# A change to a kernel

A Trainium2 kernel in Tile. Each change is traced through the code before it is run; then its result is given, and at the end why.

## The inputs

From the reference program:

~~~python
kernel_name = 'mk_cond_seq_d1_seqx_r2_a43de0'
~~~

The reference program's inputs, by name, type and shape:

~~~text
x: float32 [16, 512, 512]
cond_1024: float32 [16, 512]
mask_BxSxSx11_ik0: int32 [16, 512, 512, 11]
L0_cond_W_self: float32 [512, 1024]
L0_cond_b_self: float32 [512]
L0_cond_w_bias: float32 [11]
L0_cond_b_bias: float32 []
L0_cond_Wq: float32 [2, 512, 512]
L0_cond_bq: float32 [2, 512]
L0_cond_Wk: float32 [2, 512, 512]
L0_cond_bk: float32 [2, 512]
L0_cond_Wout: float32 [2, 16, 32, 512]
L0_cond_bout: float32 [2, 512]
~~~

## The kernel

This version passes the check below.

~~~python
from contextlib import ExitStack
import concourse.bass as bass
import concourse.tile as tile
from concourse import mybir
from concourse._compat import with_exitstack
F32 = mybir.dt.float32
I32 = mybir.dt.int32
AF = mybir.ActivationFunctionType
ALU = mybir.AluOpType
AX = mybir.AxisListType
P = 128
NEG = -9000000000000000.0
@with_exitstack
def gat_kernel(
    ctx: ExitStack,
    tc: tile.TileContext,
    xT,
    xn,
    xkvT,
    qT,
    adj,
    wsT,
    b_self,
    b_row,
    w_bias,
    b_bias,
    wq,
    bq,
    wkT,
    bk,
    woT,
    bout,
    out,
):
    nc = tc.nc
    B, F, N = xT.shape
    NG, L = adj.shape[3], adj.shape[4]
    H, DH = 16, 32
    C = F // P
    HL = P // DH
    NT = N // P
    BM = B * NG
    S = 2 * NG
    W = H * S
    R = P // 2
    SCALE = float(1.0 / DH**0.5)
    PSUM = bass.MemoryType.PSUM
    DRAM = bass.MemoryType.DRAM
    const = ctx.enter_context(tc.tile_pool(name="const", bufs=1))
    dram = ctx.enter_context(tc.tile_pool(name="dram", bufs=1, space=DRAM))
    load = ctx.enter_context(tc.tile_pool(name="load", bufs=2))
    sfp = ctx.enter_context(tc.tile_pool(name="sfp", bufs=3))
    msk = ctx.enter_context(tc.tile_pool(name="msk", bufs=2))
    ps_s = ctx.enter_context(tc.tile_pool(name="ps_s", bufs=2, space=PSUM))
    ps_acc = ctx.enter_context(tc.tile_pool(name="ps_acc", bufs=4, space=PSUM))
    ws_v = const.tile([P, C, F], F32, name="ws_v")
    qw = const.tile([P, C, B], F32, name="qw")
    bo = const.tile([P, C], F32, name="bo")
    wb_sb = const.tile([P, L], F32, name="wb_sb")
    bb_sb = const.tile([P, 1], F32, name="bb_sb")
    kvn = const.tile([P, C, BM], F32, name="kvn")
    g0 = const.tile([P, C, W], F32, name="g0")
    zero = const.tile([32, P], F32, name="zero")
    cq_d = dram.tile([B, H, 2, NG], F32, name="cq_d")
    vw_d = dram.tile([2, BM, F], F32, name="vw_d")
    bd_d = dram.tile([B, 32, HL, 2, C, DH], F32, name="bd_d")
    g_d = dram.tile([C * C, P, B - 2, W // C], F32, name="g_d")
    g1_d = dram.tile([C * C, P, W // C], F32, name="g1_d")
    nz_d = dram.tile([B, N], F32, name="nz_d")
    xs, xns, rss, adjs, nzs, sfs, cqs, gs, vds = {}, {}, {}, {}, {}, {}, {}, {}, {}
    adds, fulls, wts, outs, held, sf_ps, conds, prods = {}, {}, {}, [], [None], {}, {}, {}
    def load_x(b):
        xs[b] = load.tile([P, C, N], F32, tag="x", name=f"x{b}", bufs=4)
        nc.sync.dma_start(xs[b], xT[b].rearrange("(c p) n -> p c n", p=P))
    def load_xn(b, h):
        t = xns[b, h] = load.tile([P, 2, F], F32, tag="xn", name=f"xn{b}_{h}")
        nc.sync.dma_start(t, xn[b].rearrange("(p j) f -> p j f", j=4)[:, 2 * h : 2 * h + 2])
    def load_adj(b, h):
        t = adjs[b, h] = load.tile([P, 2, S * L], I32, tag="adj", name=f"adj{b}_{h}", bufs=3)
        nc.sync.dma_start(
            t, adj[b, h * 2 * P : (h + 1) * 2 * P].rearrange("(t p) d m l -> p t (d m l)", p=P)
        )
    def load_cq(b):
        cqs[b] = load.tile([P, H // 2, S], F32, tag="cq", name=f"cq{b}")
        for a in range(2):
            nc.sync.dma_start(
                cqs[b][bass.ts(a, R)].rearrange("p h m -> p (h m)"),
                cq_d[b : b + 1, bass.ts(a, H // 2)].rearrange("b h d m -> b (h d m)").partition_broadcast(R),
            )
    def load_keys(b):
        gs[b] = gp.tile([P, C, W], F32, tag="g", name=f"g{b}")
        src = g1_d if b == 1 else g_d[:, :, b - 2]
        nc.sync.dma_start(gs[b].rearrange("p c (a w) -> p (c a) w", a=C), src.rearrange("x p w -> p x w"))
    def load_values(b):
        vds[b] = gp.tile([P, HL, 2, C, DH], F32, tag="vd", name=f"vd{b}", bufs=1)
        for q in range(4):
            nc.sync.dma_start(vds[b][bass.ts(q, 32)], bd_d[b])
    bb = bd_d.rearrange("b r e i c g -> b r e i (c g)")
    def clear_blocks(zero):
        for e in range(HL):
            for i in range(2):
                j = (e * S) // 32 + i
                lo, hi = max(e * S, 32 * j) - 32 * j, min(e * S + S, 32 * j + 32) - 32 * j
                for a, z in ((0, lo), (hi, 32)):
                    if a < z:
                        nc.sync.dma_start(
                            bb[:, a:z, e, i].rearrange("b r w -> r b w"),
                            zero[: z - a].unsqueeze(1).to_broadcast([z - a, B, P]),
                        )
    def blocks():
        vv = vw_d.rearrange("d (b m) (e w) -> d b m e w", m=NG, e=HL)
        for e in range(HL):
            for i in range(2):
                j = (e * S) // 32 + i
                for d in range(2):
                    lo = max(e * S + d * NG, 32 * j)
                    hi = min(e * S + (d + 1) * NG, 32 * j + 32)
                    if lo < hi:
                        m, r = lo - e * S - d * NG, lo - 32 * j
                        nc.sync.dma_start(bb[:, r : r + hi - lo, e, i], vv[d, :, m : m + hi - lo, e])
    def row_sum(b, j):
        if j == 0:
            rss[b] = msk.tile([P, 4], F32, tag="rs", name=f"rs{b}")
        t = xns[b, j // 2]
        nc.scalar.activation(t[:, j % 2], t[:, j % 2], AF.Identity, accum_out=rss[b][:, j : j + 1])
    def row_mask(b, queue=nc.sync):
        t = msk.tile([P, 4], F32, tag="nz4", name=f"nz4_{b}")
        nc.vector.tensor_scalar(t, rss[b], 0.0, None, ALU.not_equal)
        queue.dma_start(nz_d[b].rearrange("(p j) -> p j", j=4), t)
    def load_nz(b, queue=nc.sync):
        nzs[b] = load.tile([P, N], F32, tag="nz", name=f"nz{b}")
        queue.dma_start(nzs[b], nz_d[b : b + 1].partition_broadcast(P))
    def row_sums(b):
        t = rss[b] = load.tile([P, 2, F], F32, tag="xn", name=f"rx{b}")[:, 0]
        nc.gpsimd.tensor_add(t, xs[b][:, 0], xs[b][:, 1])
        for k in range(2, C):
            nc.gpsimd.tensor_add(t, t, xs[b][:, k])
    def row_flags(b):
        ps = ps_acc.tile([P, 512], F32, tag="acc", name=f"ps_nz{b}")
        nc.tensor.matmul(ps[:, :N], ones, rss[b], start=True, stop=True)
        nzs[b] = load.tile([P, N], F32, tag="nz", name=f"nz{b}")
        nc.vector.tensor_scalar(nzs[b], ps[:, :N], 0.0, None, ALU.not_equal)
    def self_feat(b, f, h, parts=((0, range(C)), (1, range(C)))):
        lo, hi = max(NG, h * N // 2), (h + 1) * N // 2
        for i, ks in parts:
            if (i, ks[0]) == (0, 0):
                if (f, h) == (0, 0):
                    sfs[b] = sfp.tile([P, C, N], F32, tag="sf", name=f"sf{b}")
                    nc.scalar.copy(sfs[b][:, :, :NG], kvn[:, :, bass.ts(b, NG)])
                held[0] = ps_acc.tile([P, 512], F32, tag="acc", name=f"ps_sf{b}_{f}{h}")
            for k in ks:
                for a in range(2):
                    nc.tensor.matmul(
                        held[0][bass.ts(a, R), i * N // 2 : i * N // 2 + hi - lo],
                        ws_v[:, k, bass.ds((2 * f + i) * P + a * R, R)], xs[b][:, k, lo:hi],
                        start=(k == 0), stop=(k == C - 1),
                    )
            if (i, ks[-1]) == (1, C - 1):
                sf_ps[b, f, h] = held[0]
    def self_copy(b, f, h):
        lo, hi = max(NG, h * N // 2), (h + 1) * N // 2
        ps = sf_ps.pop((b, f, h))
        for i in range(2):
            nc.vector.scalar_tensor_tensor(
                sfs[b][:, 2 * f + i, lo:hi], nzs[b][:, lo:hi], qw[:, 2 * f + i, b : b + 1],
                ps[:, i * N // 2 : i * N // 2 + hi - lo], ALU.mult, ALU.add,
            )
    def mask_mul(b, h):
        a = adjs[b, h]
        p = prods[b, h] = msk.tile([P, 2 * S, L], F32, tag="prod", name=f"prod{b}_{h}", bufs=1)
        nc.scalar.copy(p.rearrange("p m l -> p (m l)"), a.rearrange("p t m -> p (t m)"))
        nc.gpsimd.tensor_mul(p, p, wb_sb.unsqueeze(1).to_broadcast([P, 2 * S, L]))
    def mask_count(b, h):
        a = adjs.pop((b, h))
        cond = conds[b, h] = msk.tile([P, 2 * S], F32, tag="cond", name=f"cond{b}_{h}")
        nc.vector.tensor_reduce(cond, a.rearrange("p t (m l) -> p (t m) l", l=L), AX.X, ALU.add)
        nc.vector.tensor_scalar(cond, cond, 0.0, NEG, ALU.is_le, ALU.mult)
    def mask_add(b, h):
        nm = 2 * S
        lb = msk.tile([P, nm], F32, tag="lb", name=f"lb{b}_{h}")
        nc.vector.tensor_reduce(lb, prods.pop((b, h)), AX.X, ALU.add)
        add = msk.tile([P, nm], F32, tag="add", name=f"add{b}_{h}")
        nc.vector.scalar_tensor_tensor(add, conds.pop((b, h)), bb_sb, lb, ALU.add, ALU.add)
        both = adds[b, h] = msk.tile([P, 2, 2, S], F32, tag="both", name=f"both{b}_{h}")
        for a in range(2):
            for g in range(2):
                nc.scalar.copy(
                    both[bass.ts(a, R), :, g], add[bass.ts(g, R)].rearrange("p (t m) -> p t m", t=2)
                )
    def full_add(b, nt):
        f = fulls[b, nt] = msk.tile([P, H * S], F32, tag="full", name=f"full{b}_{nt}").rearrange(
            "p (g h m) -> p g h m", g=2, m=S
        )
        shape = [P, 2, H // 2, S]
        nc.gpsimd.tensor_add(
            f, cqs[b].unsqueeze(1).to_broadcast(shape),
            adds[b, nt // 2][:, nt % 2].unsqueeze(2).to_broadcast(shape),
        )
    def scores(b, nt, g, ps):
        keys = gs[b].rearrange("p c (a w) -> p c a w", a=2)
        for k in range(C):
            for a in range(2):
                nc.tensor.matmul(
                    ps[bass.ts(a, R), g, : W // 2], sfs[b][:, k, bass.ds(nt * P + g * R, R)], keys[:, k, a],
                    start=(k == 0), stop=(k == C - 1),
                )
    full = [P, 2, H, NG]
    def weigh(b, nt, ps):
        pw = ps[:, :, : W // 2]
        p4 = pw.rearrange("p a (h m) -> p a h m", m=NG)
        nc.vector.tensor_add(pw, pw, fulls.pop((b, nt)).rearrange("p g h m -> p g (h m)"))
        mx = soft.tile([P, 2, H], F32, tag="mx", name=f"mx{b}_{nt}")
        nc.vector.tensor_reduce(mx, p4, AX.X, ALU.max)
        s = soft.tile(full, F32, tag="s", name=f"s{b}_{nt}", bufs=3)
        nc.vector.tensor_sub(s, p4, mx.unsqueeze(3).to_broadcast(full))
        return s
    def expo(s):
        sw = s.rearrange("p a h m -> p (a h m)")
        nc.scalar.activation(sw, sw, AF.Exp)
    def weigh_half(b, nt, ps, s, a):
        pw = ps[:, a, : W // 2]
        p3 = pw.rearrange("p (h m) -> p h m", m=NG)
        f = fulls[b, nt].rearrange("p g h m -> p g (h m)")[:, a]
        nc.vector.tensor_add(pw, pw, f)
        mx = soft.tile([P, H], F32, tag="mxh", name=f"mx{b}_{nt}{a}")
        nc.vector.tensor_reduce(mx, p3, AX.X, ALU.max)
        nc.vector.tensor_sub(s[:, a], p3, mx.unsqueeze(2).to_broadcast([P, H, NG]))
        nc.scalar.activation(s[:, a], s[:, a], AF.Exp)
    def turn_half(b, nt, s, a):
        sm = soft.tile([P, H], F32, tag="smh", name=f"sm{b}_{nt}{a}")
        nc.vector.tensor_reduce(sm, s[:, a], AX.X, ALU.add)
        nc.vector.reciprocal(sm, sm)
        nc.vector.tensor_mul(s[:, a], s[:, a], sm.unsqueeze(2).to_broadcast([P, H, NG]))
        nc.vector.transpose(
            wts[b][:, nt, bass.ts(a, W // 2)], s[:, a].rearrange("p h m -> p (h m)")
        )
    def normal(b, nt, s):
        sm = soft.tile([P, 2, H], F32, tag="sm", name=f"sm{b}_{nt}")
        nc.vector.tensor_reduce(sm, s, AX.X, ALU.add)
        nc.vector.reciprocal(sm, sm)
        nc.gpsimd.tensor_mul(s, s, sm.unsqueeze(3).to_broadcast(full))
    def turn(b, nt, s):
        if nt == 0:
            wts[b] = work.tile([P, NT, W], F32, tag="wt", name=f"wt{b}")
        nc.vector.transpose(wts[b][:, nt], s.rearrange("p a h m -> p (a h m)"))
    def attend(b, n, banks, tiles=slice(0, NT)):
        wt = wts[b][:, tiles].rearrange("p t (g w) -> p (t g) w", g=2)
        for i in range(2):
            for e in range(HL):
                j = n * HL * S // 32 + e * S // 32 + i
                for q in range(4):
                    r = bass.ts(q, 32)
                    nc.tensor.matmul(
                        banks[q][bass.ts(e, DH)].rearrange("p (t n) -> p t n", n=32),
                        vds[b][r, e, i, q // 2 * 2 + n], wt[r, :, bass.ts(j, 32)],
                        start=(i == 0), stop=(i == 1),
                    )
    def nodes(t, q):
        return t.rearrange("p c (t q n) -> p (c t) q n", q=2, n=32)[:, :, q]
    def finish(b, o, ns, banks):
        for q in range(4):
            c = bass.ds(q // 2 * 2 + ns[0], len(ns))
            nc.vector.tensor_add(
                nodes(o[:, c], q % 2), banks[q].rearrange("p (a n) -> p a n", n=32),
                nodes(sfs[b][:, c], q % 2),
            )
        for n in ns:
            for k in (n, n + 2):
                nc.scalar.activation(o[:, k], o[:, k], AF.Relu, bias=bo[:, k : k + 1])
    def residual(b, c, o):
        nc.gpsimd.tensor_add(o[:, c], o[:, c], xs[b][:, c])
        outs.append((b, c, o))
    def store():
        for b, c, o in outs:
            nc.sync.dma_start(out[b, bass.ts(c, P)], o[:, c])
        outs.clear()
    with tc.tile_pool(name="setup", bufs=1) as sp:
        wq_sb = sp.tile([P, 2, C, F], F32, name="wq_sb")
        wo_sb = sp.tile([P, 2, C, F], F32, name="wo_sb")
        khT = sp.tile([P, 2 * C, BM], F32, name="khT")
        kvT = sp.tile([P, C, BM], F32, name="kvT")
        q_sb = sp.tile([P, C, B], F32, name="q_sb")
        bs_sb = sp.tile([P, C], F32, name="bs_sb")
        bk_sb = sp.tile([P, 2, C], F32, name="bk_sb")
        bq_sb = sp.tile([P, 2, C], F32, name="bq_sb")
        bo_sb = sp.tile([P, 2, C], F32, name="bo_sb")
        bqw = sp.tile([P, 2, C], F32, name="bqw")
        bqbd = sp.tile([P, 2, C, DH], F32, name="bqbd")
        ones = sp.tile([P, P], F32, name="ones")
        br_sb = sp.tile([P, F], F32, name="br_sb")
        ws_q = load.tile([P, C, F], F32, tag="x", name="ws_q", bufs=4)
        wk_sb = [sfp.tile([P, C, F], F32, tag="sf", name=f"wk{d}") for d in range(2)]
        with tc.tile_pool(name="setup_k", bufs=1) as sk, tc.manual_schedule():
            xkv = sk.tile([P, C, BM], F32, name="xkv")
            nzk = sk.tile([P, BM], F32, name="nzk")
            rsk = sk.tile([P, BM], F32, name="rsk")
            nc.vector.memset(ones, 1.0)
            nc.vector.memset(bqbd, 0.0)
            nc.gpsimd.memset(zero, 0.0)
            warm = ps_acc.tile([P, 512], F32, tag="acc", name="ps_warm")
            for _ in range(8):
                nc.tensor.matmul(warm[:, :P], ones, ones, start=True, stop=True)
            def rows(sb, src):
                nc.sync.dma_start(sb, src.rearrange("(c p) f -> p c f", p=P))
            def kv_rows(k, n):
                rows(xkv[:, k : k + n], xkvT[k * P : (k + n) * P])
                rows(ws_v[:, k : k + n], wsT[k * P : (k + n) * P])
            kv_rows(0, 1)
            kv_rows(1, 1)
            kv_rows(2, 2)
            rows(q_sb, qT)
            rows(ws_q, wsT[F:])
            nc.sync.dma_start(bs_sb, b_self)
            for d in range(2):
                rows(wk_sb[d], wkT[d])
            nc.sync.dma_start(bk_sb, bk)
            for d in range(2):
                rows(wq_sb[:, d], wq[d])
            nc.sync.dma_start(br_sb, b_row.partition_broadcast(P))
            load_x(0)
            nc.sync.dma_start(wb_sb, w_bias.partition_broadcast(P))
            load_adj(0, 0)
            nc.sync.dma_start(bq_sb, bq)
            nc.sync.dma_start(bb_sb, b_bias.partition_broadcast(P))
            nc.sync.dma_start(bo_sb, bout)
            for d in range(2):
                rows(wo_sb[:, d], woT[d])
            load_x(1)
            load_adj(0, 1)
            nc.gpsimd.tensor_add(rsk, xkv[:, 0], xkv[:, 1])
            for k in range(2, C):
                nc.gpsimd.tensor_add(rsk, rsk, xkv[:, k])
            kv_ps = [ps_acc.tile([P, 512], F32, tag="acc", name=f"ps_kv{fc}") for fc in range(C)]
            def kv_terms(fc, k):
                nc.tensor.matmul(
                    kv_ps[fc][:, :BM], ws_v[:, k, bass.ts(fc, P)], xkv[:, k],
                    start=(k == 0), stop=(k == C - 1),
                )
            for k in range(2):
                for fc in range(C):
                    kv_terms(fc, k)
            for fc in range(2):
                for k in range(2, C):
                    kv_terms(fc, k)
            ps = ps_s.tile([P, 2, 512], F32, tag="s", name="ps_q")
            for fc in range(C):
                for i in range(C):
                    nc.tensor.matmul(
                        ps[:, fc % 2, fc // 2 * B : (fc // 2 + 1) * B],
                        ws_q[:, i, bass.ts(fc, P)], q_sb[:, i],
                        start=(i == 0), stop=(i == C - 1),
                    )
            nc.vector.tensor_copy(
                qw.rearrange("p (i a) b -> p a i b", a=2),
                ps[:, :, : 2 * B].rearrange("p a (i b) -> p a i b", b=B),
            )
            ps = ps_s.tile([P, 2, 512], F32, tag="s", name="ps_nzk")
            nc.tensor.matmul(ps[:, 0, :BM], ones, rsk, start=True, stop=True)
            nc.vector.tensor_scalar(nzk, ps[:, 0, :BM], 0.0, None, ALU.not_equal)
            for fc in range(2, C):
                for k in range(2, C):
                    kv_terms(fc, k)
            for fc in range(C):
                qp = sk.tile([P, B, NG], F32, tag="qp", name=f"qp{fc}", bufs=3)
                engine = nc.gpsimd if fc % 2 else nc.vector
                engine.tensor_mul(
                    qp, nzk.rearrange("p (b m) -> p b m", m=NG),
                    qw[:, fc].unsqueeze(2).to_broadcast([P, B, NG]),
                )
                nc.vector.tensor_add(
                    kvn[:, fc], kv_ps[fc][:, :BM], qp.rearrange("p b m -> p (b m)")
                )
                nc.scalar.activation(kvT[:, fc], kvn[:, fc], AF.Identity, bias=bs_sb[:, fc : fc + 1])
            row_sums(0)
            def key_rows(d, jc):
                ps = ps_acc.tile([P, 512], F32, tag="acc", name=f"ps_k{d}{jc}")
                for k in range(C):
                    nc.tensor.matmul(
                        ps[:, :BM], wk_sb[d][:, k, bass.ts(jc, P)], kvT[:, k],
                        start=(k == 0), stop=(k == C - 1),
                    )
                nc.scalar.activation(
                    khT[:, d * C + jc], ps[:, :BM], AF.Identity, bias=bk_sb[:, d, jc : jc + 1],
                )
            def bias_terms(d, c):
                t = msk.tile([P, H * S], F32, tag="full", name=f"bqt{d}{c}")[:, :F]
                nc.vector.scalar_tensor_tensor(
                    t, wq_sb[:, d, c], 1.0, br_sb, ALU.mult, ALU.mult, accum_out=bqw[:, d, c : c + 1],
                )
            def biases():
                nc.vector.tensor_add(bqw, bqw, bq_sb)
                for hl in range(HL):
                    nc.vector.tensor_scalar(
                        bqbd[bass.ts(hl, DH), :, :, hl], bqw[bass.ts(hl, DH)], SCALE, None, ALU.mult
                    )
                nc.vector.tensor_add(bo, bo_sb[:, 0], bo_sb[:, 1])
                nc.vector.tensor_add(bo, bo, bs_sb)
        with tc.tile_pool(name="setup_g", bufs=4) as sg, tc.manual_schedule():
            def bias_scores(d):
                ps = ps_acc.tile([P, 512], F32, tag="acc", name=f"ps_c{d}")
                for c in range(C):
                    nc.tensor.matmul(
                        ps[bass.ts(c, DH), :BM], bqbd[:, d, c], khT[:, d * C + c],
                        start=True, stop=True,
                    )
                t = msk.tile([P, H * S], F32, tag="full", name=f"c{d}")[:, :BM]
                nc.scalar.copy(t, ps[:, :BM])
                for c in range(C):
                    nc.gpsimd.dma_start(
                        cq_d[:, bass.ts(c, HL), d].rearrange("b h m -> h b m"),
                        t[c * DH : c * DH + HL].rearrange("p (b m) -> p b m", m=NG),
                    )
            def values(t, ds, k):
                rows = min(P, BM - t * P)
                if k == 0:
                    held[0] = ps_acc.tile([P, 512], F32, tag="acc", name=f"ps_v{t}{ds[0]}")
                ps = held[0]
                for i, d in enumerate(ds):
                    nc.tensor.matmul(
                        ps[bass.ds(i * rows, rows)], kvT[:, k, bass.ds(t * P, rows)], wo_sb[:, d, k],
                        start=(k == 0), stop=(k == C - 1),
                    )
                if k == C - 1:
                    v = msk.tile([P, H * S], F32, tag="full", name=f"v{t}{ds[0]}")[:, :F].rearrange(
                        "p (e c g) -> p e c g", c=C, g=DH
                    )
                    nc.vector.tensor_copy(v, ps.rearrange("p (c e g) -> p e c g", c=C, g=DH))
                    for i, d in enumerate(ds):
                        nc.gpsimd.dma_start(
                            vw_d[d, bass.ds(t * P, rows)],
                            v[bass.ds(i * rows, rows)].rearrange("p e c g -> p (e c g)"),
                        )
            stages = {}
            HB = B // 2
            def keys(runs):
                pairs = [ps_s.tile([P, 2, 512], F32, tag="s", name=f"ps_g{runs[0]}{i}") for i in range(2)]
                at = 0
                for fc, hg, d, lo, hi in runs:
                    n = (hi - lo) * HB * NG
                    for hl in range(HL):
                        r = bass.ts(hl, DH)
                        nc.tensor.matmul(
                            pairs[hl // 2][:, hl % 2, at : at + n], wq_sb[r, d, hg, bass.ts(fc, P)],
                            khT[r, d * C + hg, lo * HB * NG : hi * HB * NG], start=True, stop=True,
                        )
                    at += n
                at = 0
                for fc, hg, d, lo, hi in runs:
                    n = (hi - lo) * HB * NG
                    if (fc, hg) not in stages:
                        stages[fc, hg] = sg.tile([P, B, HL, 2, NG], F32, tag="st", name=f"st{fc}{hg}")
                    st = stages[fc, hg]
                    for half in range(2):
                        to = st[:, lo * HB : hi * HB, bass.ts(half, 2), d].rearrange("p b h m -> p h b m")
                        of = pairs[half][:, :, at : at + n].rearrange("p h (b m) -> p h b m", m=NG)
                        if half == 0:
                            nc.scalar.activation(to, of, AF.Copy, scale=SCALE)
                        else:
                            nc.vector.tensor_scalar(to, of, SCALE, None, ALU.mult)
                    at += n
                    if d == 1 and hi == 2:
                        nc.sync.dma_start(
                            g0[:, fc, bass.ts(hg, W // C)], st[:, 0].rearrange("p h d m -> p (h d m)")
                        )
                        nc.sync.dma_start(g1_d[C * fc + hg], st[:, 1].rearrange("p h d m -> p (h d m)"))
                        nc.sync.dma_start(g_d[C * fc + hg], st[:, 2:])
            def self_step(b, f, h, i, k):
                self_feat(b, f, h, ((i, (k, k + 1)),))
                if (i, k) == (1, C - 2):
                    self_copy(b, f, h)
            other = [(biases, ()), (row_flags, (0,)), (bias_scores, (0,)), (bias_scores, (1,))]
            other += [(self_step, (0, 0, 0, i, k)) for i in range(2) for k in (0, 2)]
            other += [(values, (t, (d,), k)) for t in range(2) for d in range(2) for k in range(C)]
            other += [(values, (2, (0, 1), k)) for k in range(C)] + [(row_flags, (1,))]
            other += [(self_step, (0, 1, 0, i, k)) for i in range(2) for k in (0, 2)]
            halves = [(fc, hg, d, i) for fc in range(C) for hg in range(C) for d in range(2) for i in range(2)]
            bursts = []
            for n in range(0, len(halves), 3):
                runs = []
                for fc, hg, d, i in halves[n : n + 3]:
                    if runs and runs[-1][:3] == (fc, hg, d):
                        runs[-1] = (fc, hg, d, runs[-1][3], i + 1)
                    else:
                        runs.append((fc, hg, d, i, i + 1))
                bursts.append(runs)
            rest = [(d, hg) for hg in range(C) for d in range(2)]
            first = None
            done = 0
            for n, runs in enumerate(bursts):
                while rest and any(fc == 0 and (d, hg) == rest[0] for fc, hg, d, _, _ in runs):
                    key_rows(*rest.pop(0))
                    if n == 0:
                        key_rows(*rest.pop(0))
                keys(runs)
                if rest:
                    for d in range(2):
                        bias_terms(d, n)
                    continue
                first = n if first is None else first
                while done * (len(bursts) - first) < (n + 1 - first) * len(other):
                    f, args = other[done]
                    f(*args)
                    done += 1
                if n == 6:
                    mask_mul(0, 0)
                    mask_count(0, 0)
                if n == 8:
                    mask_add(0, 0)
                    load_cq(0)
                    row_sums(1)
                if n == 18:
                    full_add(0, 0)
    soft = ctx.enter_context(tc.tile_pool(name="soft", bufs=2))
    gp = ctx.enter_context(tc.tile_pool(name="gp", bufs=2))
    work = ctx.enter_context(tc.tile_pool(name="work", bufs=2))
    gs[0] = g0
    with tc.manual_schedule():
        load_keys(1)
        prev = None
        o = None
        banks = None
        for b in range(B):
            def ahead(nt):
                if nt < 2:
                    return ((b, nt, 1),)
                return ((b + 1, 0, 0), (b + 1, 1, 0)) if nt == 3 and b + 1 < B else ()
            for nt in range(NT):
                store()
                if nt == 0 and b + 2 < B:
                    load_xn(b + 2, 0)
                    load_xn(b + 2, 1)
                if nt == 1:
                    if b + 1 < B:
                        load_adj(b + 1, 0)
                        load_cq(b + 1)
                    if b == 0:
                        clear_blocks(zero)
                        blocks()
                if nt == 2:
                    load_values(b)
                    if 0 < b < B - 1:
                        load_keys(b + 1)
                    if b + 2 < B:
                        load_x(b + 2)
                    if b + 1 < B:
                        load_adj(b + 1, 1)
                if prev is not None:
                    normal(*prev)
                ps = ps_s.tile([P, 2, 512], F32, tag="s", name=f"ps_s{b}_{nt}")
                for part in ahead(nt):
                    self_feat(*part)
                if nt == 2 and b > 0:
                    banks = [ps_acc.tile([P, 512], F32, tag="acc", name=f"ps_o{b - 1}_{q}") for q in range(4)]
                    for n in range(2):
                        attend(b - 1, n, [t[:, bass.ts(n, N // 2)] for t in banks])
                    o = work.tile([P, C, N], F32, tag="o", name=f"o{b - 1}")
                    finish(b - 1, o, (0, 1), banks)
                for g in range(2):
                    scores(b, nt, g, ps)
                if nt == 0:
                    mask_mul(b, 1)
                    mask_count(b, 1)
                if nt == 1:
                    mask_add(b, 1)
                if nt == 2 and b + 1 < B:
                    mask_mul(b + 1, 0)
                    mask_count(b + 1, 0)
                if nt == 3 and b + 1 < B:
                    mask_add(b + 1, 0)
                last = b == B - 1
                for part in ahead(nt):
                    self_copy(*part)
                if nt == 3 and b + 2 < B:
                    row_mask(b + 2)
                if last and nt == NT - 1:
                    s = soft.tile(full, F32, tag="s", name=f"s{b}_{nt}", bufs=3)
                    weigh_half(b, nt, ps, s, 0)
                    turn(*prev)
                    weigh_half(b, nt, ps, s, 1)
                else:
                    s = weigh(b, nt, ps)
                    expo(s)
                    if prev is not None:
                        turn(*prev)
                if nt < NT - 1:
                    full_add(b, nt + 1)
                elif b + 1 < B:
                    full_add(b + 1, 0)
                if nt >= 2 and b > 0:
                    residual(b - 1, 2 * nt - 4, o)
                    residual(b - 1, 2 * nt - 3, o)
                if b + 2 < B:
                    if 0 < nt < 3:
                        row_sum(b + 2, 2 * nt - 2)
                        row_sum(b + 2, 2 * nt - 1)
                    if nt == 3:
                        load_nz(b + 2)
                prev = (b, nt, s)
        store()
        b = B - 1
        turn_half(*prev, 0)
        turn_half(*prev, 1)
        o = work.tile([P, C, N], F32, tag="o", name=f"o{b}")
        out_b = out[b].rearrange("(c p) n -> p c n", p=P)
        most = [ps_acc.tile([P, 512], F32, tag="acc", name=f"ps_o{b}_{q}") for q in range(4)]
        pairs = [ps_s.tile([P, 2, 512], F32, tag="s", name=f"ps_o{b}_{q}_2") for q in range(2)]
        rest = [pairs[q // 2][:, q % 2] for q in range(4)]
        parts = []
        for lo, hi, banks in ((0, NT - 1, most), (NT - 1, NT, rest)):
            width = (hi - lo) * R
            parts.append((slice(2 * lo, 2 * hi), slice(lo * P, hi * P), width, banks))
            for n in range(2):
                attend(b, n, [t[:, bass.ts(n, width)] for t in banks], slice(lo, hi))
        for ts, ns, width, banks in parts:
            for q in range(4):
                c = bass.ds(q // 2 * 2, 2)
                def of(t):
                    return t[:, c].rearrange("p c (t q n) -> p c t q n", q=2, n=32)[:, :, ts, q % 2]
                nc.vector.tensor_add(
                    of(o), banks[q][:, : 2 * width].rearrange("p (c t n) -> p c t n", c=2, n=32), of(sfs[b])
                )
            for c in range(C):
                nc.scalar.activation(o[:, c, ns], o[:, c, ns], AF.Relu, bias=bo[:, c : c + 1])
        ns = parts[0][1]
        for c in range(3):
            nc.gpsimd.tensor_add(o[:, c, ns], o[:, c, ns], xs[b][:, c, ns])
            nc.sync.dma_start(out_b[:, c, ns], o[:, c, ns])
        ns = parts[1][1]
        nc.vector.tensor_add(o[:, :, ns], o[:, :, ns], xs[b][:, :, ns])
        nc.sync.dma_start(out_b[:, :, ns], o[:, :, ns])
        ns = parts[0][1]
        nc.vector.tensor_add(o[:, 3, ns], o[:, 3, ns], xs[b][:, 3, ns])
        nc.sync.dma_start(out_b[:, 3, ns], o[:, 3, ns])
def kernel(**inputs):
    import numpy as np
    import concourse.bacc as bacc
    from concourse.bass_utils import run_bass_kernel_spmd
    given = {k: np.asarray(v) for k, v in inputs.items()}
    x = given["x"]
    mask = given["mask_BxSxSx11_ik0"]
    w = {k[len("L0_cond_"):]: v for k, v in given.items() if k.startswith("L0_cond_")}
    B, N, F = x.shape
    NG = 20
    def chunked(a):
        return np.moveaxis(a.reshape(*a.shape[:-1], F // P, P), -1, 0)
    host = {
        "xT": x.transpose(0, 2, 1),
        "xn": x,
        "xkvT": x[:, :NG].reshape(B * NG, F).T,
        "qT": given["cond_1024"].T,
        "adj": np.stack([mask[:, :, :NG], mask[:, :NG].transpose(0, 2, 1, 3)], axis=2),
        "wsT": w["W_self"].T,
        "b_self": chunked(w["b_self"]),
        "b_row": w["b_self"].reshape(1, -1),
        "w_bias": w["w_bias"].reshape(1, -1),
        "b_bias": w["b_bias"].reshape(1, 1),
        "wq": w["Wq"],
        "bq": chunked(w["bq"]),
        "wkT": w["Wk"].transpose(0, 2, 1),
        "bk": chunked(w["bk"]),
        "woT": w["Wout"].reshape(2, F, F).transpose(0, 2, 1),
        "bout": chunked(w["bout"]),
    }
    nc = bacc.Bacc("TRN2", target_bir_lowering=False, num_devices=1)
    arrays, args = {}, []
    for name, a in host.items():
        a = np.ascontiguousarray(a)
        arrays[f"in_{name}"] = a
        args.append(nc.dram_tensor(f"in_{name}", a.shape, mybir.dt.from_np(a.dtype), kind="ExternalInput").ap())
    args.append(nc.dram_tensor("out_T", (B, F, N), F32, kind="ExternalOutput").ap())
    with tile.TileContext(nc) as tc:
        gat_kernel(tc, *args)
    r = run_bass_kernel_spmd(nc, [arrays], core_ids=[0])
    return np.ascontiguousarray(np.asarray(r.results[0]["out_T"]).transpose(0, 2, 1))
~~~

## The check

Each version is built for the chip and then run in the instruction-level simulator with its race detector on. The run must end, and the outputs must be finite and agree with the reference within bounds. A version can fail by a data race, a semaphore race, a deadlock, NaN or inf, wrong values, a read of memory that it has not written, or a refusal by the build. The simulator fills memory that was never written with NaN and refuses most reads of bytes that still belong to an earlier tile. Tile gives a tile its slot at its first write; tiles of one tag take their slots in the order in which the code first writes them, while other ready work may be reordered; a deadlock over slots is found when the kernel is built. The race detector takes semaphore waits and drains, with what follows from them, as order. Queue order serves between TensorE's matmuls and transposes, except in the row-tile case below; on another engine it does not order a compute instruction's write after an earlier compute instruction's read, whatever the distance. It also counts as data races, when nothing orders them, two engines on one PSUM bank and 32-partition quadrant, reads included; two matmuls from different row tiles of one tiling mode into one bank and quadrant; and two Pool instructions in which different Q7 cores both read or both write the same 16 partitions, the cores being counted from each operand's start partition. A wait on an engine's compute instruction covers its earlier compute instructions. Most reads of SBUF or PSUM bytes last written under another tensor's name are refused, padding included.

## Change 1, to the kernel above

~~~diff
--- before.py
+++ after.py
@@ -61,6 +61,7 @@
     kvn = const.tile([P, C, BM], F32, name="kvn")
     g0 = const.tile([P, C, W], F32, name="g0")
     zero = const.tile([32, P], F32, name="zero")
+    ident = const.tile([P, P], F32, name="ident")
     cq_d = dram.tile([B, H, 2, NG], F32, name="cq_d")
     vw_d = dram.tile([2, BM, F], F32, name="vw_d")
     bd_d = dram.tile([B, 32, HL, 2, C, DH], F32, name="bd_d")
@@ -196,13 +197,16 @@
             f, cqs[b].unsqueeze(1).to_broadcast(shape),
             adds[b, nt // 2][:, nt % 2].unsqueeze(2).to_broadcast(shape),
         )
-    def scores(b, nt, g, ps):
+    def put_masks(b, nt, g, ps):
+        f = fulls[b, nt].rearrange("p g h m -> p g (h m)")
+        nc.tensor.matmul(ps[:, g, : W // 2], ident, f[:, g], start=True, stop=False)
+    def scores(b, nt, g, ps, start=True):
         keys = gs[b].rearrange("p c (a w) -> p c a w", a=2)
         for k in range(C):
             for a in range(2):
                 nc.tensor.matmul(
                     ps[bass.ts(a, R), g, : W // 2], sfs[b][:, k, bass.ds(nt * P + g * R, R)], keys[:, k, a],
-                    start=(k == 0), stop=(k == C - 1),
+                    start=start and k == 0, stop=(k == C - 1),
                 )
     full = [P, 2, H, NG]
     def weigh(b, nt, ps):
@@ -220,8 +224,6 @@
     def weigh_half(b, nt, ps, s, a):
         pw = ps[:, a, : W // 2]
         p3 = pw.rearrange("p (h m) -> p h m", m=NG)
-        f = fulls[b, nt].rearrange("p g h m -> p g (h m)")[:, a]
-        nc.vector.tensor_add(pw, pw, f)
         mx = soft.tile([P, H], F32, tag="mxh", name=f"mx{b}_{nt}{a}")
         nc.vector.tensor_reduce(mx, p3, AX.X, ALU.max)
         nc.vector.tensor_sub(s[:, a], p3, mx.unsqueeze(2).to_broadcast([P, H, NG]))
@@ -243,7 +245,7 @@
         if nt == 0:
             wts[b] = work.tile([P, NT, W], F32, tag="wt", name=f"wt{b}")
         nc.vector.transpose(wts[b][:, nt], s.rearrange("p a h m -> p (a h m)"))
-    def attend(b, n, banks, tiles=slice(0, NT)):
+    def attend(b, n, banks, tiles=slice(0, NT), start=True, stop=True):
         wt = wts[b][:, tiles].rearrange("p t (g w) -> p (t g) w", g=2)
         for i in range(2):
             for e in range(HL):
@@ -253,7 +255,7 @@
                     nc.tensor.matmul(
                         banks[q][bass.ts(e, DH)].rearrange("p (t n) -> p t n", n=32),
                         vds[b][r, e, i, q // 2 * 2 + n], wt[r, :, bass.ts(j, 32)],
-                        start=(i == 0), stop=(i == 1),
+                        start=start and i == 0, stop=stop and i == 1,
                     )
     def nodes(t, q):
         return t.rearrange("p c (t q n) -> p (c t) q n", q=2, n=32)[:, :, q]
@@ -297,6 +299,11 @@
             nc.vector.memset(ones, 1.0)
             nc.vector.memset(bqbd, 0.0)
             nc.gpsimd.memset(zero, 0.0)
+            nc.gpsimd.memset(ident, 0.0)
+            nc.gpsimd.affine_select(
+                out=ident, in_=ident, pattern=[[-1, P]], compare_op=ALU.not_equal, fill=1.0,
+                base=0, channel_multiplier=1,
+            )
             warm = ps_acc.tile([P, 512], F32, tag="acc", name="ps_warm")
             for _ in range(8):
                 nc.tensor.matmul(warm[:, :P], ones, ones, start=True, stop=True)
@@ -555,8 +562,11 @@
                         attend(b - 1, n, [t[:, bass.ts(n, N // 2)] for t in banks])
                     o = work.tile([P, C, N], F32, tag="o", name=f"o{b - 1}")
                     finish(b - 1, o, (0, 1), banks)
+                final = b == B - 1 and nt == NT - 1
                 for g in range(2):
-                    scores(b, nt, g, ps)
+                    if final:
+                        put_masks(b, nt, g, ps)
+                    scores(b, nt, g, ps, not final)
                 if nt == 0:
                     mask_mul(b, 1)
                     mask_count(b, 1)
@@ -567,12 +577,16 @@
                     mask_count(b + 1, 0)
                 if nt == 3 and b + 1 < B:
                     mask_add(b + 1, 0)
-                last = b == B - 1
                 for part in ahead(nt):
                     self_copy(*part)
+                if b == B - 1 and nt < 2:
+                    if nt == 0:
+                        biased = work.tile([P, C, N], F32, tag="o", name="biased")
+                    for c in (2 * nt, 2 * nt + 1):
+                        nc.scalar.activation(biased[:, c], sfs[b][:, c], AF.Identity, bias=bo[:, c : c + 1])
                 if nt == 3 and b + 2 < B:
                     row_mask(b + 2)
-                if last and nt == NT - 1:
+                if final:
                     s = soft.tile(full, F32, tag="s", name=f"s{b}_{nt}", bufs=3)
                     weigh_half(b, nt, ps, s, 0)
                     turn(*prev)
@@ -584,6 +598,10 @@
                         turn(*prev)
                 if nt < NT - 1:
                     full_add(b, nt + 1)
+                    if b == B - 1 and nt < 2:
+                        ns = slice(nt * (N - P), N)
+                        for c in (2 * nt, 2 * nt + 1):
+                            nc.gpsimd.tensor_add(biased[:, c, ns], biased[:, c, ns], xs[b][:, c, ns])
                 elif b + 1 < B:
                     full_add(b + 1, 0)
                 if nt >= 2 and b > 0:
@@ -600,7 +618,7 @@
         b = B - 1
         turn_half(*prev, 0)
         turn_half(*prev, 1)
-        o = work.tile([P, C, N], F32, tag="o", name=f"o{b}")
+        o = gp.tile([P, C, W], F32, tag="g", name=f"o{b}")[:, :, :N]
         out_b = out[b].rearrange("(c p) n -> p c n", p=P)
         most = [ps_acc.tile([P, 512], F32, tag="acc", name=f"ps_o{b}_{q}") for q in range(4)]
         pairs = [ps_s.tile([P, 2, 512], F32, tag="s", name=f"ps_o{b}_{q}_2") for q in range(2)]
@@ -608,29 +626,39 @@
         parts = []
         for lo, hi, banks in ((0, NT - 1, most), (NT - 1, NT, rest)):
             width = (hi - lo) * R
-            parts.append((slice(2 * lo, 2 * hi), slice(lo * P, hi * P), width, banks))
+            ts = slice(2 * lo, 2 * hi)
+            def of(t, q):
+                c = bass.ds(q // 2 * 2, 2)
+                return t[:, c].rearrange("p c (t q n) -> p c t q n", q=2, n=32)[:, :, ts, q % 2]
+            for q in range(4):
+                nc.tensor.matmul(
+                    banks[q][:, : 2 * width].rearrange("p (c t n) -> p c t n", c=2, n=32), ident,
+                    of(biased, q), start=True, stop=False,
+                )
             for n in range(2):
-                attend(b, n, [t[:, bass.ts(n, width)] for t in banks], slice(lo, hi))
-        for ts, ns, width, banks in parts:
-            for q in range(4):
-                c = bass.ds(q // 2 * 2, 2)
-                def of(t):
-                    return t[:, c].rearrange("p c (t q n) -> p c t q n", q=2, n=32)[:, :, ts, q % 2]
-                nc.vector.tensor_add(
-                    of(o), banks[q][:, : 2 * width].rearrange("p (c t n) -> p c t n", c=2, n=32), of(sfs[b])
-                )
-            for c in range(C):
-                nc.scalar.activation(o[:, c, ns], o[:, c, ns], AF.Relu, bias=bo[:, c : c + 1])
-        ns = parts[0][1]
-        for c in range(3):
-            nc.gpsimd.tensor_add(o[:, c, ns], o[:, c, ns], xs[b][:, c, ns])
-            nc.sync.dma_start(out_b[:, c, ns], o[:, c, ns])
-        ns = parts[1][1]
-        nc.vector.tensor_add(o[:, :, ns], o[:, :, ns], xs[b][:, :, ns])
-        nc.sync.dma_start(out_b[:, :, ns], o[:, :, ns])
-        ns = parts[0][1]
-        nc.vector.tensor_add(o[:, 3, ns], o[:, 3, ns], xs[b][:, 3, ns])
-        nc.sync.dma_start(out_b[:, 3, ns], o[:, 3, ns])
+                attend(b, n, [t[:, bass.ts(n, width)] for t in banks], slice(lo, hi), False, n == 1)
+            parts.append([
+                (of(o, q), banks[q][:, : 2 * width].rearrange("p (c t n) -> p c t n", c=2, n=32), of(xs[b], q))
+                for q in range(4)
+            ])
+        def end(to, ps, x):
+            nc.vector.tensor_max(to, ps, x)
+        def send(c, lo, hi, queue):
+            queue.dma_start(out_b[:, c : c + 2, lo * P : hi * P], o[:, c : c + 2, lo * P : hi * P])
+        end(*parts[0][0])
+        end(*parts[0][1])
+        send(0, 0, NT - 1, nc.sync)
+        for to, ps, x in parts[0][2:]:
+            for n in range(2):
+                nc.scalar.activation(to[:, n], ps[:, n], AF.Relu)
+        for n in (2, 3):
+            ns = slice(0, (NT - 1) * P)
+            nc.gpsimd.tensor_add(o[:, n, ns], o[:, n, ns], xs[b][:, n, ns])
+        send(2, 0, NT - 1, nc.sync)
+        for q in range(4):
+            end(*parts[1][q])
+            if q % 2:
+                send(q - 1, NT - 1, NT, nc.scalar)
 def kernel(**inputs):
     import numpy as np
     import concourse.bacc as bacc
~~~

### Trace

1. The diff, in order.
- `ident`: new `const` tile [128,128] F32, 512 B per partition.
- `put_masks`: new identity matmul into `ps[:, g, :320]`; `scores` gains `start`.
- `weigh_half`: loses the PSUM add of `f`.
- `attend`: gains `start`, `stop`.
- Setup: `memset` and `affine_select` on Pool build `ident`.
- Loop: `final` replaces `last`; `biased` (tag "o" of `work`) is made for b = B-1, with ScalarE writes at nt 0 and 1 and Pool adds of `xs`.
- Tail: `o` moves to `gp` tag "g", [P,4,640] cut to 512. Banks are seeded with `biased` through `ident`; evacuation becomes `tensor_max`, or Relu and a Pool add. Some stores go to `nc.scalar`.

2. Sizes. j=4 in `load_xn` gives N=512, NT=4. F=512, so C=4. NG=20, S=40, W=640, R=64, L=11. Third `values` block: two halves of BM-256 rows fill 128 partitions, so BM=320 and B=16.

3. Does `ident` fit? Setup is the fullest time, with slots rounded to 32 B.
- `const`: 8192+256+32+64+32+5120+10240+512+512 = 24960.
- `load`: 32768+8192+10560+2560+4096 = 58176.
- `sfp`: 24576.
- `msk`: 64+64+5120+3520+640+640+640+1280 = 11968.
- `setup`: 16384+16384+10240+5120+256+160+1024+512+2048 = 52128.
- `setup_g`: 4 x 10240 = 40960, larger than `setup_k`.

The sum is 212768. The Trainium skill's SBUF page gives 224 KiB less 16 KiB of descriptor scratch, which is 212992. It fits with a thin margin that rests on the rounding used here. The main phase needs 69888 for `soft`, `gp` and `work`, less than the 93088 of setup.

4. Is `ident` an identity? The expression is `base + 1*p - j`; `not_equal` keeps the zero where p != j and fills 1.0 where p == j. All of [128,128] is written by the memset first. Both instructions are on Pool from partition 0, so each core touches its own 16 partitions, and Tile tracks the in-place dependence.

5. `put_masks` at b=15, nt=3. Who wrote `fulls[15, 3]`? `full_add(b, nt + 1)` at nt=2 wrote all 640 columns; only `weigh` pops, and it is not called for the final tile, so the key exists. Tag "full" has two slots and nothing takes that one later. The matmul is K=128, M=128, 320 columns, one bank per g.

6. Do the scores add onto it? `start=True` clears the bank's bits over four quadrants, then sets columns 0..319. The eight `scores` matmuls use `start=False` (`start and k == 0` with start False) at partitions 0 and 64, all K=128. Bits are set, so they add; TensorE queue order holds and there is no row-tile change. Layouts agree: `weigh` adds the same `p g (h m)` view to the same columns. Masked entries near -9e15 absorb a score in fp32 either way, and 0 times -9e15 is zero. `weigh_half` then reads a complete sum.

7. `biased` at b=15. Is `sfs[15]` complete when read? h=0 parts for f=0,1 were copied at (14,3). At nt=0 `ahead` gives (15,0,1), and `self_copy` precedes the activation, so chunks 0 and 1 are whole, columns :20 coming from `kvn`. At nt=1 the same holds for chunks 2 and 3. Nothing is read early.

8. Pool adds. nt=0: `slice(0, 512)` on chunks 0,1. nt=1: `slice(384, 512)` on chunks 2,3. So `biased` holds sf+bo+x, except chunks 2,3 in columns 0..383, which hold sf+bo. The loop writes these before `store`/`residual` of b=14 and shares no bytes with them.

9. Slots of tag "o", two of them. First writes: o13 at (14,2), `biased` at (15,0), o14 at (15,2). `biased` needs o12, whose stores were issued by (14,0). o14 needs o13, stored by (15,0). No waiting cycle arises. The last `o` takes a "g" slot: g14 was last read by scores at (14,3), and nothing after g15 asks for that tag. The tail of each 640 row is neither written nor read.

10. Seeds in the tail. Part 0: ts=0..5, width=192; `of(biased, q)` is [128,2,6,32], 384 columns in order c,t,n. `attend` writes `bass.ts(n, 192)` as (t n), so c equals n and the columns match. Part 1: ts=6,7, width=64, 128 columns. `of` reads `ts` late, but every call is inside its own trip. Each bank's seed has `start=True` and covers all four quadrants; every `attend` matmul then has `start=False`, so it accumulates. `stop` is False for n=0; per the PSUM page of the Trainium skill the last flag has no observable effect on hardware.

11. Do seed and attend race? The seed uses all 128 rows; `attend` uses row tile q into bank q, alone in that bank among the 32-row tiles. The stated conflict concerns different row tiles of one tiling mode; these are two modes, and queue order serves otherwise. This is the newest kind of access in the change, and how the detector classes a 128-row tile against a 32-row one is its open point.

12. Banks: `most` takes the four "acc" slots after `finish(14)` evacuated them; no `self_feat` runs at (15,2) or (15,3). `pairs` follow ps_s15_2 and ps_s15_3, both read before. VectorE and ScalarE evacuate part 0 from different banks; in part 1 all is VectorE after TensorE, with Tile's waits.

13. Values. max(a+sf+bo+x, x) = relu(a+sf+bo)+x. Part 0, q=0,1 are chunks 0,1 with x included: right. q=2,3 hold no x; Relu, then the Pool add on `slice(0, 384)`: right. Part 1, all chunks include x in 384..511: right. The sends cover (0,1) and (2,3) over 0..383 and 384..511, once each.

14. Legality: `tensor_max` has one PSUM and one SBUF input; Pool sees only SBUF; ScalarE may issue DMA. No cast or transpose. `last` has no other reader.

15. Forecast: no fault is met. The riskiest new access is the 32-row accumulation over the 128-row seed, closed by `banks[q]` being private to row tile q and by TensorE order. The thin space margin comes next.

Verdict before the run: it passes the check (chance of passing: 80 in 100).

### Result

The version passed the check. It also gave the right result on a Trainium2 chip.

## Why change 1 passed

A near version read memory that it had not written, or went out of bounds:

~~~text
RuntimeError: Attempt to read data for sbuf tensor sf15_5817 (id: 670) accessed memory that's potentially conflicting with
  - sf12_4796 (line 149, id: 554)
~~~

From that version to this one:

~~~diff
--- before.py
+++ after.py
@@ -246,5 +246,5 @@
             wts[b] = work.tile([P, NT, W], F32, tag="wt", name=f"wt{b}")
         nc.vector.transpose(wts[b][:, nt], s.rearrange("p a h m -> p (a h m)"))
-    def attend(b, n, banks, tiles=slice(0, NT), start=True):
+    def attend(b, n, banks, tiles=slice(0, NT), start=True, stop=True):
         wt = wts[b][:, tiles].rearrange("p t (g w) -> p (t g) w", g=2)
         for i in range(2):
@@ -256,5 +256,5 @@
                         banks[q][bass.ts(e, DH)].rearrange("p (t n) -> p t n", n=32),
                         vds[b][r, e, i, q // 2 * 2 + n], wt[r, :, bass.ts(j, 32)],
-                        start=start and i == 0, stop=(i == 1),
+                        start=start and i == 0, stop=stop and i == 1,
                     )
     def nodes(t, q):
@@ -578,4 +578,6 @@
                 if nt == 3 and b + 1 < B:
                     mask_add(b + 1, 0)
+                for part in ahead(nt):
+                    self_copy(*part)
                 if b == B - 1 and nt < 2:
                     if nt == 0:
@@ -583,6 +585,4 @@
                     for c in (2 * nt, 2 * nt + 1):
                         nc.scalar.activation(biased[:, c], sfs[b][:, c], AF.Identity, bias=bo[:, c : c + 1])
-                for part in ahead(nt):
-                    self_copy(*part)
                 if nt == 3 and b + 2 < B:
                     row_mask(b + 2)
@@ -632,11 +632,10 @@
                 return t[:, c].rearrange("p c (t q n) -> p c t q n", q=2, n=32)[:, :, ts, q % 2]
             for q in range(4):
-                for n in range(2):
-                    nc.tensor.matmul(
-                        banks[q][:, bass.ts(n, width)].rearrange("p (t n) -> p t n", n=32), ident,
-                        of(biased, q)[:, n], start=True, stop=False,
-                    )
+                nc.tensor.matmul(
+                    banks[q][:, : 2 * width].rearrange("p (c t n) -> p c t n", c=2, n=32), ident,
+                    of(biased, q), start=True, stop=False,
+                )
             for n in range(2):
-                attend(b, n, [t[:, bass.ts(n, width)] for t in banks], slice(lo, hi), False)
+                attend(b, n, [t[:, bass.ts(n, width)] for t in banks], slice(lo, hi), False, n == 1)
             parts.append([
                 (of(o, q), banks[q][:, : 2 * width].rearrange("p (c t n) -> p c t n", c=2, n=32), of(xs[b], q))
~~~

The easiest place to break is the new ScalarE read `nc.scalar.activation(biased[:, c], sfs[b][:, c], ...)` at b=15. It takes whole 512-column chunks of a tile still being filled. Before nt=0, the copy from `kvn` and `self_copy(15, 0, 0)` have filled only columns 0..255 of chunks 0 and 1. Columns 256..511 come from `self_copy(15, 0, 1)`, the part that `ahead(0)` returns. Likewise `self_copy(15, 1, 1)` completes chunks 2 and 3 at nt=1.

In this version `for part in ahead(nt): self_copy(*part)` stands above the activation, so each chunk is whole when read.

The near version put that loop below the activation. The activation's first read of `sf15` then reached columns not yet written; the earlier `scores` at nt=0 read only columns 0..127, which were filled. Tag "sf" has `bufs=3`, so `sf15` sits in the slot of `sf12`. The message names both tiles: a read of `sf15_5817` meets bytes still belonging to `sf12_4796`. Which chunk stopped the run is not printed; likely chunk 0 at nt=0.

The deciding rule, from the stated check and the message, is that most reads of an earlier tile's bytes under a new name are refused, this activation's read included. Tile orders a read only after writes the code has already traced, so a writer placed later in the code cannot serve it. The passing run on the chip confirms the values of this version; no chip run of the near version is shown.

The trace in hindsight. The forecast was right. Step 7 decided it: it set the `self_copy` calls for h=0 and h=1 against the activation and closed on "`self_copy` precedes the activation", the very order the near version lacked. Step 15 ranked the 32-row accumulation over the 128-row seed as riskiest instead. Step 11 left open how the detector classes that pair; the run settles that it is accepted here. The thin margin of step 3 rested on an assumed rounding; the build shows that the tiles fit, not that the rounding is exact.

To carry over. When a change adds a read of a whole tile that a loop fills in parts, list each part's writer and check that the last one is traced before the read; with rotating slots, the missing part holds an earlier tile's bytes.
